# A change to a kernel

A Trainium2 kernel in raw Bass. Each change is traced through the code before it is run; then its result is given, and at the end why.

## The inputs

From the reference program:

~~~python
kernel_name = 'mk_flamingo_gated_d1_seqx_r4_f62d6f'
~~~

The reference program's inputs, by name, type and shape:

~~~text
x: float32 [16, 100, 512]
ctx_2048: float32 [16, 361, 512]
mask_BxS2_bf1: bool [16, 361]
g_xattn: float32 [1]
g_ffn: float32 [1]
L0_xattn_Wq: float32 [512, 512]
L0_xattn_Wk: float32 [512, 128]
L0_xattn_Wv: float32 [512, 128]
L0_xattn_Wo: float32 [512, 512]
L0_ffn_w_gate: float32 [2048, 512]
L0_ffn_w_up: float32 [2048, 512]
L0_ffn_w_down: float32 [512, 2048]
L0_ffn_ln_weight: float32 [2048]
~~~

## The kernel

This version passes the check below. Parts that the changes do not touch are left out, as marked.

~~~python
from contextlib import ExitStack
import concourse.bass as bass
from concourse import mybir
F32 = mybir.dt.float32
F32R = mybir.dt.float32r
BF16 = mybir.dt.bfloat16
U8 = mybir.dt.uint8
U16 = mybir.dt.uint16
ALU = mybir.AluOpType
ACT = mybir.ActivationFunctionType
AX_X = mybir.AxisListType.X
P = 128
B, SQ, D = 16, 100, 512
SK = 361
SKP = SK + 1
CT_BUFS = 3
G, HPG, DH = 4, 4, 32
H = G * HPG
HQ = HPG * SQ
C = D // P
CTW = C * SK + 1
F = 2048
FC = F // P
NJ = F // 512
T = B * SQ
NT, TAIL = T // P, T % P
KT = 121
KT_AT = [0, 120, 240]
KT_USED = [120, 120, 121]
UNITS = len(KT_AT) * G
PAIRS = H // 2
ROWS_S = 3 * DH + 5
# ... lines 33 to 36 left out
QN = WCH * F // QCH
MASKED = float(2 ** 100)
ROUND = float(1.5 * 2 ** 23)
# ... lines 40 to 43 left out
SCORES_AT = {8 + i: (i // 4, 2 * (i % 4)) for i in range(8)}
QK_STEPS = {5: 0, 9: 1, 13: 2}
SLOTS = 4
LATE_SLOT = 3
STEPS = B + 2
# ... lines 49 to 54 stand in the diff
          3: [("t", 2, 11), ("pv", 2, 1)],
          4: [("t", 1, 0)],
          5: [("t", 1, 1), ("t", 1, 2), ("pv", 2, 2)],
          6: [("t", 1, 3)],
          7: []}
def flamingo_block(nc, x, ctx_t, mask, gates, wq, wk, wv, wo, w_ffn, ln_w, alibi_q, alibi_k, eye, out):
# ... lines 61 to 73 left out
    def over(start, *specs):
        got = []
        for name, shape, dt in specs:
            got.append(at(start, name, shape, dt))
            start += size(shape, dt)
        return got, start
# ... lines 80 to 86 left out
    o_t = new("o_t", [P, HPG, T], F32)
# ... lines 88 to 118 left out
    (xl0, xl1, xt0), e = over(r_v, ("xl0", [P, C, HQ], F32R), ("xl1", [P, C, HQ], F32R), ("xt0", [SQ, XG, D], F32))
    assert e <= r_c
    (xh0, xt1), r_x = over(r_p, ("xh0", [P, C, HQ], F32R), ("xt1", [SQ, XG, D], F32))
# ... lines 122 to 124 left out
    nm_q = new("nm_q", [SQ, 2 * H], F32R)
    nm_t = new("nm_t", [2 * H, SQ], F32R)
    row_max = [new(f"row_max{i}", [SQ, H], F32) for i in range(2)]
    inv_sum = new("inv_sum", [P, HQ], F32)
    sum_kept = new("sum_kept", [P, HQ], F32)
# ... lines 130 to 132 left out
    (aq_f,), e = over(r_x, ("aq_f", [ROWS, G, HQ], F32))
    (mask_u, mask_r), e = over(e, ("mask_u", [B, SK], U8), ("mask_r", [B, SK], F32R))
    assert e <= end_all
    (ak_f,), e = over(r_i, ("ak_f", [ROWS, G, SKP], F32))
    assert e <= r_a
    (wo_f, wo_h, wo_l), e = over(
        r_wo, ("wo_f", [P, HPG, D], F32), ("wo_h", [P, HPG, D], F32R), ("wo_l", [P, HPG, D], F32R))
    assert e <= r_i
    (oh, ol), e = over(r_wo, ("oh", [P, HPG, P], F32R), ("ol", [P, HPG, P], F32R))
    (lnw,), e = over(r_i, ("lnw", [P, F], F32))
    assert e <= r_a
    (xb0, xb1, x1_0, x1_1, xd, xq_f, xq, act0, act1, ident_b), e = over(
        r_v, ("xb0", [P, D], F32), ("xb1", [P, D], F32), ("x1_0", [P, D], F32), ("x1_1", [P, D], F32),
# ... lines 146 to 155 stand in the diff
    def cols(n):
        used[0] += n
        assert used[0] <= small.shape[1]
        return small[:, used[0] - n:used[0]]
    gate_in, gate_t = cols(2), cols(2)
    minus_half, minus_round = cols(1), cols(1)
    round_mid, minus_mid = cols(1), cols(1)
    round_up = cols(1)
# ... lines 164 to 172 left out
    f_ssq, f_zmax = cols(2), cols(2)
    f_cc, f_var, f_r, f_f, f_zm, f_ym, f_yi = (cols(1) for _ in range(7))
    f_half = cols(2)
    f_qs, f_dq = [cols(1), cols(1)], [cols(1), cols(1)]
# ... lines 177 to 182 left out
    with ctx:
        def psum(name, shape):
            return ctx.enter_context(nc.psum_tensor(name, shape, F32))
        def sem(name):
            return ctx.enter_context(nc.semaphore(name))
        bank = [psum(f"bank{i}", [P, 512]) for i in range(4)]
        wide = [psum(f"wide{i}", [P, 2, 512]) for i in range(2)]
# ... lines 190 to 223 left out
        s_done, s_maxed = sem("s_done"), sem("s_maxed")
        nm_split, nm_turned, nm_ready, nm_in = sem("nm_split"), sem("nm_turned"), sem("nm_ready"), sem("nm_in")
        st_done, exp_done = sem("st_done"), sem("exp_done")
        pv_done, o_ready = sem("pv_done"), sem("o_ready")
        log_ready, inv_ready, newton_step = sem("log_ready"), sem("inv_ready"), sem("newton_step")
        o_copied = sem("o_copied")
# ... lines 230 to 235 stand in the diff
        xd_ready, scale_step, scales_ready, c_ready = sem("xd_ready"), sem("scale_step"), sem("scales_ready"), sem("c_ready")
        ident_set = sem("ident_set")
        xq_rounded, xq_turned, xq_ready = sem("xq_rounded"), sem("xq_turned"), sem("xq_ready")
        gu_done, silu_done, h_done = sem("gu_done"), sem("silu_done"), sem("h_done")
        sq_done, z_done, zmax_done = sem("sq_done"), sem("z_done"), sem("zmax_done")
        rms_step, rms_sum_set, rms_var_set, rms_set = sem("rms_step"), sem("rms_sum_set"), sem("rms_var_set"), sem("rms_set")
        qs_ready, dq_ready = sem("qs_ready"), sem("dq_ready")
        x1_kept = sem("x1_kept")
        y_rounded = sem("y_rounded")
        y_whole = [sem(f"y_whole{n}") for n in range(2)]
        y_turned = [sem(f"y_turned{n}") for n in range(2)]
        down_done, out_ready = sem("down_done"), sem("out_ready")
        out_stored = [sem(f"out_stored{i}") for i in range(2)]
        def pairs_loop(eng, first, count, step):
            with eng.Fori(0, count // 2) as i:
                for j in range(2):
                    step(i * 2 + (first + j), (first + j) % 2, i + (first + j) // 2)
# ... lines 253 to 258 left out
        def ffn_steps(eng, step):
            for t in range(3):
                step(t, t % 2, t // 2)
# ... lines 262 to 266 left out
        def _(sp):
# ... lines 268 to 332 left out
            def attention_step(b):
# ... lines 334 to 337 left out
                elif b > 2:
                    store_max(b - 1)
                if 2 <= b < B - 2:
                    sp.wait_ge(st_done, (b - 1) * UNITS)
# ... lines 342 to 344 left out
            def load_xb(t, par, rows=P):
                if not (isinstance(t, int) and t < 2):
                    sp.wait_ge(x1_ready, t - 1)
# ... lines 348 to 356 left out
            sp.dma_start(lnw[:, :], ln_w.rearrange("(a n) -> a n", a=1).broadcast_to([P, F])).then_inc(lnw_in, 16)
            def store_out(t, par, rows=P):
                sp.wait_ge(out_ready, t + 1)
                sp.dma_start(out_rows[bass.ds(t * P, rows)], ob[par][0:rows, :]).then_inc(out_stored[par], 16)
# ... lines 361 to 375 stand in the diff
                    load_xb(t + 2, t % 2, P if t + 2 < NT else TAIL)
                if t == 1:
                    sp.wait_ge(pv_done, B * 3)
# ... lines 379 to 385 stand in the diff
        @block.gpsimd
        def _(pool):
            def passed():
                pool.sem_inc(pool_passed, 1)
            def x_rstd(s, par, turn):
                pool.wait_ge(mv_done, (s + 1) * XG)
                passed()
                nc.gpsimd.tensor_scalar(var_eps[par][0:SQ, :], mv[par][0:SQ, 1:2 * XG:2], LN_EPS, None, ALU.add).then_inc(var_set, 1)
                pool.wait_ge(var_set, s + 1)
                nc.gpsimd.tensor_tensor(rstd[par][0:SQ, :], var_eps[par][0:SQ, :],
                                        minus_half[0:SQ, :].broadcast_to([SQ, XG]), ALU.pow).then_inc(rstd_set, 1)
# ... lines 397 to 409 left out
            def quantise(n):
                buf = quant_in[n % 2][:, :]
                pool.wait_ge(quant_loaded[n % 2], (n // 2 + 1) * 16)
                nc.gpsimd.tensor_scalar(buf, buf, w_scale[:, n // 8:n // 8 + 1], ROUND, ALU.mult, ALU.add).then_inc(quant_step, 1)
                pool.wait_ge(quant_step, n * 2 + 1)
                nc.gpsimd.tensor_scalar(buf, buf, ROUND + 1.0, ROUND - 1.0, ALU.min, ALU.max).then_inc(quant_step, 1)
# ... lines 416 to 428 left out
            def ln_rstd(t, rows=P):
                pool.wait_ge(ln_step, t * 2 + 2)
                passed()
                nc.gpsimd.tensor_scalar(f_ve[0:rows], f_mv[0:rows, 1:2], LN_EPS, None, ALU.add).then_inc(f_rstd_set, 1)
                pool.wait_ge(f_rstd_set, t * 2 + 1)
                nc.gpsimd.tensor_tensor(f_rstd[0:rows], f_ve[0:rows], minus_half[0:rows], ALU.pow).then_inc(f_rstd_set, 1)
# ... lines 435 to 440 left out
            def weigh(t, par, blocks, rows=P):
                for j in blocks:
                    if j == 0 and not (isinstance(t, int) and t < 2):
                        pool.wait_ge(y_whole[0], t - 1)
                        pool.wait_ge(y_whole[1], t - 1)
                    pool.wait_ge(h_done, t * NJ + (j + 1))
                    c = slice(512 * j, 512 * j + 512)
                    nc.gpsimd.tensor_tensor(z[par][0:rows, c], h[0:rows, c], lnw[0:rows, c], ALU.mult).then_inc(z_done, 1)
            def y_first(t, par, rows=P):
                pool.wait_ge(y_rounded, t * 2 + 1)
                if not (isinstance(t, int) and t == 0):
                    pool.wait_ge(y_turned[0], t * 16)
                passed()
                nc.gpsimd.tensor_scalar(y_int[0:rows, 0:F // 2], z[par][0:rows, 0:F // 2], -ROUND, 1.0, ALU.add, ALU.mult).then_inc(y_whole[0], 1)
            def rms(t, rows=P):
                pool.wait_ge(rms_sum_set, t + 1)
                passed()
                nc.gpsimd.tensor_scalar(f_var[0:rows], f_cc[0:rows], RMS_EPS, None, ALU.add).then_inc(rms_var_set, 1)
                pool.wait_ge(rms_var_set, t + 1)
                nc.gpsimd.tensor_tensor(f_r[0:rows], f_var[0:rows], minus_half[0:rows], ALU.pow).then_inc(rms_set, 1)
            def keep_x1(t, par, turn, rows=P):
                pool.wait_ge(x1_ready, t + 1)
                if not (isinstance(t, int) and t < 2):
                    pool.wait_ge(out_stored[par], turn * 16)
                passed()
                nc.gpsimd.tensor_copy(ob[par][0:rows, :], x1[par][0:rows, :]).then_inc(x1_kept, 1)
            def ffn_step(t, par, turn, rows=P, ahead=P, ahead2=P):
                weigh(t, par, (0,), rows)
# ... lines 469 to 475 stand in the diff
                weigh(t, par, (2, 3), rows)
                rms(t, rows)
                keep_x1(t, par, turn, rows)
# ... lines 479 to 499 stand in the diff
                return nc.scalar.activation(dst, src, ACT.Identity, scale=scale)
            def x_high(s):
                for c in range(C):
                    act.wait_ge(xt_done, s * C + (c + 1))
                    if c == 0 and s > 1:
                        act.wait_ge(q_done, (s - 1) * HPG)
                    copy_high(xh[s % 2][:, c, :], bank[c][:, 0:HQ]).then_inc(xh_ready, 1)
# ... lines 507 to 513 left out
            def sum_abs(n):
                buf = abs_buffer(n)
                act.wait_ge(abs_loaded[buf], 16 * abs_count(n))
                nc.scalar.activation(abs_bufs[buf][:, :], abs_bufs[buf][:, :], ACT.Abs,
                                     accum_out=w_abs[:, n:n + 1]).then_inc(abs_done, 1)
            def q_high(s, heads):
                for h in heads:
                    act.wait_ge(q_done, s * HPG + (h + 1))
                    if h == 0 and s > 1:
                        act.wait_ge(q_stored[s % 2], 16 * XG * (s // 2))
                    copy_high(qhl[s % 2][:, :, 0, h * SQ:(h + 1) * SQ], bank4[h][:, 0:HQ].rearrange("p (b q) -> p b q", b=XG),
                              scale=float(DH) ** -0.5).then_inc(qh_ready, 1)
# ... lines 526 to 553 left out
            def ctx_step(b):
# ... lines 555 to 559 left out
                copy_high(v_all[:, b, :], bank[2 + b % 2][0:KT, 0:3 * P]).then_inc(v_ready, 1)
                act.wait_ge(k_done, b + 1)
                copy_high(k_all[:, b, 0, :], bank[b % 2][:, 0:SKP]).then_inc(kh_ready, 1)
# ... lines 563 to 566 left out
            def exps(b, *units):
                for j in units:
                    act.wait_ge(st_done, b * UNITS + (j + 1))
                    if j % G == 0 and b > 0:
                        act.wait_ge(pv_done, b * 3 - (2 - j // G))
                    nc.scalar.activation(p_t[:, j, :], bank[j % 2][0:KT, 0:HQ], ACT.Exp).then_inc(exp_done, 1)
            def turned_max(b):
# ... lines 574 to 576 left out
                copy_high(nm_t[:, :], wide[1][0:2 * H, 0, 400:400 + SQ]).then_inc(nm_ready, 1)
            def keep_pv(b):
                act.wait_ge(pv_done, b * 3 + 3)
                if b > 0:
                    act.wait_ge(newton_step, b * 2 - 1)
                nc.scalar.activation(sum_kept[:, :], bank[3][:, 0:HQ], ACT.Identity).then_inc(o_copied, 1)
                nc.scalar.activation(o_t[:, :, b * SQ:(b + 1) * SQ], bank[2][:, 0:HQ].rearrange("p (h q) -> p h q", h=HPG),
                                     ACT.Identity).then_inc(o_copied, 1)
            def log_sums(b):
                act.wait_ge(o_copied, b * 2 + 1)
                if not (isinstance(b, int) and b == 0):
                    act.wait_ge(o_ready, b)
                nc.scalar.activation(log_sum[:, :], sum_kept[:, :], ACT.Ln).then_inc(log_ready, 1)
            def inverse_sums(b):
# ... lines 591 to 598 stand in the diff
                    op = copy_high(oh[:, :, r:r + rows], o_t[:, :, bass.ds(t * P, rows)])
                op.then_inc(oh_ready, 1)
            def xq_round(t, rows=P):
                act.wait_ge(scales_ready, t + 1)
                if not (isinstance(t, int) and t == 0):
                    act.wait_ge(xq_turned, t)
                nc.scalar.activation(xq_f[0:rows, :], xd[0:rows, :], ACT.Identity, bias=round_mid[0:rows],
                                     scale=f_s[0:rows]).then_inc(xq_rounded, 1)
            def xq_out(t, rows=P):
                act.wait_ge(xq_turned, t + 1)
                turned = (wide[1][:, 0, :] if isinstance(t, int) and t == 0 else bank[2][:, :]).bitcast(U16)
                nc.scalar.activation(xq[:, :, 0:rows], turned[:, 0:C * P].rearrange("p (c n) -> p c n", c=C)[:, :, 0:rows],
                                     ACT.Identity, bias=minus_mid).then_inc(xq_ready, 1)
            def attention_step(b):
                if b >= 2:
                    exps(b - 2, 4, 5)
                if b >= 3:
                    log_sums(b - 3)
                    inverse_sums(b - 3)
                if 2 <= b <= B:
                    turned_max(b - 1)
                if b == B + 1:
# ... lines 621 to 633 stand in the diff
            for b in range(B):
                ctx_step(b)
                if b == 12:
                    turned_max(0)
            for b in range(1, STEPS):
                attention_step(b)
                if b == 9:
                    act.wait_ge(wo_in, 16)
                    copy_high(wo_h[:, :, :], wo_f[:, :, :]).then_inc(wo_high, 1)
# ... lines 643 to 650 stand in the diff
                act.wait_ge(gu_done, t * NJ + (j + 1))
                if not (isinstance(t, int) and t == 0 and j < 2):
                    act.wait_ge(h_done, t * NJ + (j - 1))
                nc.scalar.activation(silu_g[j % 2][0:rows, :], wide[j % 2][0:rows, 0, :], ACT.Silu,
                                     scale=f_cg[par][0:rows]).then_inc(silu_done, 1)
            def square(t, n, rows):
                act.wait_ge(h_done, t * NJ + 2 * (n + 1))
                if not (isinstance(t, int) and t == 0 and n == 0):
                    act.wait_ge(sq_done, t * 2 + n)
                if n == 0 and not (isinstance(t, int) and t == 0):
                    act.wait_ge(rms_sum_set, t)
                nc.scalar.activation(sq_junk[0:rows, :], h[0:rows, F // 2 * n:F // 2 * (n + 1)], ACT.Square,
                                     accum_out=f_ssq[0:rows, n:n + 1]).then_inc(sq_done, 1)
            def y_round(t, par, n, rows=P):
                if n == 0:
                    act.wait_ge(qs_ready, t + 1)
                half = z[par][0:rows, F // 2 * n:F // 2 * (n + 1)]
                nc.scalar.activation(half, half, ACT.Identity, bias=round_up[0:rows],
                                     scale=f_qs[par][0:rows]).then_inc(y_rounded, 1)
            def y_second(t, par, rows=P):
                act.wait_ge(y_rounded, t * 2 + 2)
                if not (isinstance(t, int) and t == 0):
# ... lines 673 to 679 stand in the diff
                silu(t, par, 0, rows)
# ... lines 681 to 686 stand in the diff
                square(t, 0, rows)
                if ahead2:
                    o_high(t + 2, ahead2)
                silu(t, par, 2, rows)
                silu(t, par, 3, rows)
                if ahead:
# ... lines 693 to 713 stand in the diff
            nc.vector.memset(minus_round, -ROUND)
            nc.vector.memset(round_mid, ROUND + MIDDLE)
            nc.vector.memset(round_up, ROUND)
# ... lines 717 to 722 left out
            def stats_x(s, par):
                if s > 0:
                    dve.wait_ge(x_in[par], 16 * ((s + 1) // 2))
                for k in range(XG):
                    if s == 0:
                        dve.wait_ge(x_first[k], 16)
                    nc.vector.bn_stats(bn6[par][0:SQ, 6 * k:6 * k + 6], xt[par][:, k, :]).then_inc(bn_done, 1)
                for k in range(XG):
                    dve.wait_ge(bn_done, XG * s + k + 1)
                    nc.vector.bn_aggr(mv[par][0:SQ, 2 * k:2 * k + 2], bn6[par][0:SQ, 6 * k:6 * k + 6]).then_inc(mv_done, 1)
            def norm_x(s, par):
                dve.wait_ge(rstd_set, s + 1)
                for k in range(XG):
                    nc.vector.tensor_scalar(xt[par][:, k, :], xt[par][:, k, :], mv[par][0:SQ, 2 * k:2 * k + 1],
                                            rstd[par][0:SQ, k:k + 1], ALU.subtract, ALU.mult).then_inc(xn_ready, 1)
            def x_low(s):
                for c in range(C):
                    dve.wait_ge(xh_ready, s * C + c + 1)
                    nc.vector.tensor_tensor(xl[s % 2][:, c, :], bank[c][:, 0:HQ], xh[s % 2][:, c, :].bitcast(F32), ALU.subtract).then_inc(xl_ready, 1)
# ... lines 742 to 796 left out
            def largest_scores(b, u):
                dve.wait_ge(s_done, b * PAIRS + (u + 1))
                nc.vector.tensor_reduce(row_max[b % 2][:, 2 * u:2 * u + 2], wide[u % 2][0:SQ, :, 0:SK], AX_X, ALU.max).then_inc(s_maxed, 1)
            def split_max(b):
                dve.wait_ge(s_maxed, b * PAIRS + PAIRS)
                if b > 0:
                    dve.wait_ge(nm_turned, b)
                nc.vector.tensor_scalar(nm_q[:, 0:H], row_max[b % 2][:, :], -1.0, None, ALU.mult).then_inc(nm_split, 1)
                dve.wait_ge(nm_split, b * 2 + 1)
                nc.vector.scalar_tensor_tensor(out=nm_q[:, H:2 * H], in0=row_max[b % 2][:, :], scalar=-1.0,
                                               in1=nm_q[:, 0:H].bitcast(F32), op0=ALU.mult, op1=ALU.subtract).then_inc(nm_split, 1)
            def normalise(b, step):
                if step == 0:
                    dve.wait_ge(inv_ready, b + 1)
                    nc.vector.tensor_tensor(log_sum[:, :], sum_kept[:, :], inv_sum[:, :], ALU.mult).then_inc(newton_step, 1)
                elif step == 1:
                    dve.wait_ge(newton_step, b * 2 + 1)
                    nc.vector.scalar_tensor_tensor(out=log_sum[:, :], in0=log_sum[:, :], scalar=2.0, in1=inv_sum[:, :],
                                                   op0=ALU.subtract, op1=ALU.mult).then_inc(newton_step, 1)
                else:
                    dve.wait_ge(newton_step, b * 2 + 2)
                    o = o_t[:, :, bass.ds(b * SQ, SQ)]
                    nc.vector.scalar_tensor_tensor(out=o, in0=o, scalar=-1.0, in1=log_sum[:, :].rearrange("p (h q) -> p h q", h=HPG),
                                                   op0=ALU.mult, op1=ALU.mult).then_inc(o_ready, 1)
            for b in range(B):
# ... lines 822 to 824 left out
                if b in SCORES_AT:
                    old, first = SCORES_AT[b]
                    for u in range(first, first + 2):
# ... lines 828 to 833 stand in the diff
            for b in range(2, B):
                for u in range(PAIRS):
                    largest_scores(b, u)
                    if b >= 3:
                        for step in NORMALISE_BEHIND.get(u, ()):
                            normalise(b - 3, step)
# ... lines 840 to 843 left out
            def residual(t, par, turn, rows=P):
                r = slice(0, rows)
                dve.wait_ge(wo_done, t + 1)
# ... lines 847 to 853 stand in the diff
                dve.wait_ge(x1_ready, t + 1)
                nc.vector.bn_stats(f_bn[0:rows], x1[par][0:rows, :]).then_inc(ln_step, 1)
            def x1_mean_var(t, rows=P):
                dve.wait_ge(ln_step, t * 2 + 1)
                dve.sem_inc(dve_passed, 1)
                nc.vector.bn_aggr(f_mv[0:rows], f_bn[0:rows]).then_inc(ln_step, 1)
            def center(t, par, rows=P):
                r = slice(0, rows)
                dve.wait_ge(ln_step, t * 2 + 2)
                if not (isinstance(t, int) and t == 0):
                    dve.wait_ge(xq_rounded, t)
                nc.vector.tensor_scalar(xd[r, :], x1[par][r, :], f_mv[r, 0:1], None, ALU.subtract).then_inc(xd_ready, 1)
            def xd_largest(t, rows=P):
                r = slice(0, rows)
                dve.wait_ge(xd_ready, t + 1)
                nc.vector.tensor_reduce(f_am[r], xd[r, :], AX_X, ALU.max, apply_absolute_value=True).then_inc(scale_step, 1)
            def xq_scales(t, par, rows=P):
                r = slice(0, rows)
                dve.wait_ge(f_rstd_set, t * 2 + 2)
                dve.wait_ge(scale_step, t * 3 + 1)
                nc.vector.tensor_scalar(f_amc[r], f_am[r], f_rstd[r], Q_EPS, ALU.mult, ALU.max).then_inc(scale_step, 1)
                dve.wait_ge(scale_step, t * 3 + 2)
                nc.vector.reciprocal(f_inv[r], f_amc[r]).then_inc(scale_step, 1)
                nc.vector.tensor_scalar(f_cg[par][r], f_amc[r], w_g[r], None, ALU.mult).then_inc(c_ready, 1)
                dve.wait_ge(scale_step, t * 3 + 3)
                nc.vector.tensor_scalar(f_s[r], f_inv[r], f_rstd[r], 127.0, ALU.mult, ALU.mult).then_inc(scales_ready, 1)
            def h_factors(t, par, rows=P):
                r = slice(0, rows)
                nc.vector.tensor_scalar(f_c[par][r], f_amc[r], w_u[r], None, ALU.mult).then_inc(c_ready, 1)
                dve.wait_ge(c_ready, t * 3 + 2)
                nc.vector.tensor_scalar(f_c2[par][r], f_c[par][r], f_c[par][r], 1.0 / F, ALU.mult, ALU.mult).then_inc(c_ready, 1)
# ... lines 885 to 891 left out
            def largest(t, par, n, rows=P):
                r = slice(0, rows)
                dve.wait_ge(z_done, t * NJ + 2 * (n + 1))
                nc.vector.tensor_reduce(f_zmax[r, n:n + 1], z[par][r, F // 2 * n:F // 2 * (n + 1)], AX_X, ALU.max,
                                        apply_absolute_value=True).then_inc(zmax_done, 1)
            def mean_square(t, par, rows=P):
                r = slice(0, rows)
                dve.wait_ge(sq_done, t * 2 + 2)
                dve.wait_ge(c_ready, t * 3 + 3)
                nc.vector.tensor_scalar(f_cc[r], f_ssq[r, 0:1], f_ssq[r, 1:2], f_c2[par][r], ALU.add, ALU.mult).then_inc(rms_sum_set, 1)
            def whole_largest(t, rows=P):
                r = slice(0, rows)
                dve.wait_ge(zmax_done, t * 2 + 2)
                nc.vector.tensor_reduce(f_zm[r], f_zmax[r], AX_X, ALU.max).then_inc(rms_step, 1)
            def h_scales(t, par, rows=P):
                r = slice(0, rows)
                n = t * 4
                dve.wait_ge(rms_set, t + 1)
                nc.vector.tensor_scalar(f_f[r], f_r[r], f_c[par][r], None, ALU.mult).then_inc(rms_step, 1)
                dve.wait_ge(rms_step, n + 2)
                nc.vector.tensor_scalar(f_ym[r], f_zm[r], f_f[r], Q_EPS, ALU.mult, ALU.max).then_inc(rms_step, 1)
                dve.wait_ge(rms_step, n + 3)
                nc.vector.reciprocal(f_yi[r], f_ym[r]).then_inc(rms_step, 1)
                nc.vector.tensor_scalar(f_dq[par][r], f_ym[r], w_dg[r], None, ALU.mult).then_inc(dq_ready, 1)
                dve.wait_ge(rms_step, n + 4)
                nc.vector.tensor_scalar(f_qs[par][r], f_yi[r], f_f[r], 127.0, ALU.mult, ALU.mult).then_inc(qs_ready, 1)
            def second_sublayer(t, par, rows=P):
                r = slice(0, rows)
                dve.wait_ge(down_done, t + 1)
                dve.wait_ge(x1_kept, t + 1)
# ... lines 922 to 941 stand in the diff
                whole_largest(t, rows)
                h_scales(t, par, rows)
                if not (isinstance(t, int) and t == 0):
                    second_sublayer(t - 1, 1 - par)
            residual(0, 0, 0)
            x1_stats(0, 0)
            nc.vector.tensor_copy(ident_b[:, :], ident[:, :]).then_inc(ident_set, 1)
            x1_mean_var(0)
            center(0, 0)
# ... lines 951 to 973 stand in the diff
        def _(pe):
            def three_pass(dst, pairs):
                last = len(pairs) * 3 - 1
                n = 0
                for (ah, al), (bh, bl) in pairs:
                    for a, b in ((ah, bh), (al, bh), (ah, bl)):
                        mm = nc.tensor.matmul(dst, a, b, start=(n == 0), stop=(n == last))
                        n += 1
                return mm
            def turn_x(s):
                for c in range(C):
                    for k in range(XG):
# ... lines 986 to 989 left out
                        mm = nc.tensor.transpose(bank[c][:, k * SQ:(k + 1) * SQ], xt[s % 2][:, k, c * P:(c + 1) * P], ident[0:SQ, 0:SQ])
                    mm.then_inc(xt_done, 1)
            def project_q(s, heads):
# ... lines 993 to 995 left out
                for h in heads:
                    if s > 0:
                        pe.wait_ge(ql_ready, HPG * (s - 1) + h + 1)
                    cs = slice(h * P, (h + 1) * P)
# ... lines 1000 to 1008 left out
            def ctx_step(b):
# ... lines 1010 to 1013 left out
                for kt, k0 in enumerate(KT_AT):
                    for c in range(C):
                        mm = nc.tensor.matmul(bank[2 + b % 2][0:KT, kt * P:(kt + 1) * P], tile[:, c * SK + k0:c * SK + k0 + KT],
# ... lines 1017 to 1028 left out
            def scores(b, u):
# ... lines 1030 to 1037 left out
                for k in range(2):
                    g, h = divmod(2 * u + k, HPG)
                    mm = nc.tensor.matmul(wide[u % 2][0:SQ, k, 0:SKP], qs[b % SLOTS][0:ROWS_S, g, h * SQ:(h + 1) * SQ],
# ... lines 1041 to 1053 left out
            def values_and_sums(b, kt):
# ... lines 1055 to 1061 left out
                for g in range(G):
                    mm = nc.tensor.matmul(bank[3][32 * g:32 * g + 32, 0:HQ], ones_keys[0:n, :], p_t[0:n, kt * G + g, :],
# ... lines 1064 to 1068 left out
            def behind(b, u):
                for kind, old, n in BEHIND[u]:
# ... lines 1071 to 1074 left out
                    elif kind == "pv":
# ... lines 1076 to 1080 left out
            for b in range(B):
# ... lines 1082 to 1084 left out
                if b in SCORES_AT:
                    new, first = SCORES_AT[b]
                    for u in range(first, first + 2):
                        scores(new, u)
            for u in range(PAIRS):
                if u > 0:
                    behind(1, u)
            weight_totals()
            for b in range(2, B):
                for u in range(PAIRS):
                    scores(b, u)
                    behind(b, u)
            def attention_out(t, rows=P):
                pe.wait_ge(ol_ready, t + 1)
# ... lines 1099 to 1107 stand in the diff
                pe.wait_ge(xq_rounded, t + 1)
                dst = (wide[1][:, 0, :] if isinstance(t, int) and t == 0 else bank[2][:, :]).bitcast(BF16)
                if isinstance(t, int) and t == 0:
# ... lines 1111 to 1113 left out
                for c in range(C):
                    mm = nc.tensor.transpose(dst[:, c * P:c * P + rows], low[0:rows, 2 * c * P:2 * (c + 1) * P:2], ident_b[0:rows, 0:rows])
                mm.then_inc(xq_turned, 1)
            def gate_up(t, blocks, rows=P):
                for j in blocks:
                    if j == 0:
                        pe.wait_ge(xq_ready, t + 1)
                    if not (isinstance(t, int) and t == 0 and j < 2):
                        pe.wait_ge(h_done, t * NJ + (j - 1))
                    for m in range(2):
                        for c in range(C):
                            mm = nc.tensor.matmul(wide[j % 2][0:rows, m, :], xq[:, c, 0:rows],
                                                  w_q[:, m * C + c, 512 * j:512 * j + 512], start=(c == 0), stop=(c == C - 1))
                    mm.then_inc(gu_done, 1)
            def down(t, n, rows=P):
                if n == 0 and not (isinstance(t, int) and t == 0):
                    pe.wait_ge(out_ready, t)
                pe.wait_ge(y_turned[n], t * 16 + 16)
                for k in range(8 * n, 8 * n + 8):
                    mm = nc.tensor.matmul(bank[1][0:rows, :], yq[:, k, 0:rows], w_q[:, 2 * C + k // 4, (k % 4) * D:(k % 4 + 1) * D],
                                          start=(k == 0), stop=(k == FC - 1))
                if n == 1:
                    mm.then_inc(down_done, 1)
            def ffn_step(t, par, turn, rows=P, ahead=P, ahead2=P):
# ... lines 1138 to 1146 stand in the diff
                if behind:
                    down(t - 1, 0)
                if ahead:
                    turn_xq(t + 1, ahead)
                if behind:
                    down(t - 1, 1)
            behind(B, 0)
            attention_out(0)
            for u in range(1, PAIRS):
                behind(B, u)
            pe.wait_ge(quant_done, QN)
            scores_t(B - 1, 4)
            scores_t(B - 1, 5)
            values_and_sums(B - 1, 0)
# ... lines 1161 to 1172 stand in the diff
                if j == 0:
                    pe.wait_ge(xq_ready, NT + 1)
                pe.wait_ge(h_done, NT * NJ + (j - 1))
                for m in range(2):
                    for c in range(C):
                        for i in range(2):
                            f0 = 512 * (j + 2 * i)
                            mm = nc.tensor.matmul(wide[j][64 * i:64 * i + 64, m, :], xq[:, c, 64 * i:64 * i + 64],
                                                  w_q[:, m * C + c, f0:f0 + 512], start=(c == 0), stop=(c == C - 1),
# ... lines 1182 to 1199 stand in the diff
            ffn_steps(pe, ffn_step)
            gate_up_halves(0)
            gate_up_halves(1)
            swap_halves()
            down(NT - 1, 0)
            down(NT - 1, 1)
            down_halves()
def _constants():
# ... lines 1208 to 1211 left out
    m = np.repeat(slopes[:, None], SQ, 1)
    mq = (m * np.arange(SQ, dtype=np.float32)[None, :]).astype(np.float32)
# ... lines 1214 to 1218 left out
    return rows_q.reshape(5, G, HQ), rows_k.reshape(7, G, SKP), np.eye(P, dtype=np.float32)
# ... lines 1220 to 1249 left out
~~~

## The check

Each version is built for the chip and then run in the instruction-level simulator with its race detector on. The run must end, and the outputs must be finite and agree with the reference within bounds. A version can fail by a data race, a semaphore race, a deadlock, NaN or inf, wrong values, a read of memory that it has not written, or a refusal by the build. The simulator fills memory that was never written with NaN and refuses most reads of bytes that still belong to an earlier tile. The race detector takes semaphore waits and drains, with what follows from them, as order. Queue order serves between TensorE's matmuls and transposes, except in the row-tile case below; on another engine it does not order a compute instruction's write after an earlier compute instruction's read, whatever the distance. It also counts as data races, when nothing orders them, two engines on one PSUM bank and 32-partition quadrant, reads included; two matmuls from different row tiles of one tiling mode into one bank and quadrant; and two Pool instructions in which different Q7 cores both read or both write the same 16 partitions, the cores being counted from each operand's start partition. A wait on an engine's compute instruction covers its earlier compute instructions. Most reads of SBUF or PSUM bytes last written under another tensor's name are refused, padding included.

## Change 1, to the kernel above

~~~diff
--- before.py
+++ after.py
@@ -49,6 +49,7 @@
 STORED_K = 2 * SKP * 4
 QUANT_BYTES = QCH * 2
 NORMALISE_BEHIND = {3: (0, 1), 5: (2,)}
+O_TILES = (2, 3, 4, B)
 BEHIND = {0: [("t", 2, 4), ("t", 2, 5), ("pv", 2, 0), ("turn", 1, 0), ("t", 2, 6), ("t", 2, 7)],
           1: [("t", 2, 8)],
           2: [("t", 2, 9), ("t", 2, 10)],
@@ -146,10 +147,10 @@
         ("xd", [P, D], F32), ("xq_f", [P, D], F32), ("xq", [P, C, P], BF16), ("act0", [P, 512], F32),
         ("act1", [P, 512], F32), ("ident_b", [P, P], BF16))
     assert e <= r_c
-    (h, z0, z1, yq, ob0, ob1, sq_junk, y_int, lnw_halves), e = over(
+    (h, z0, z1, yq, ob0, ob1, sq_junk, y_int, lnw_halves, yq_halves), e = over(
         r_a, ("h", [P, F], F32), ("z0", [P, F], F32), ("z1", [P, F], F32), ("yq", [P, FC, P], BF16),
         ("ob0", [P, D], F32), ("ob1", [P, D], F32), ("sq_junk", [P, F // 2], F32),
-        ("y_int", [P, F], BF16), ("lnw_halves", [P, F // 2], F32))
+        ("y_int", [P, F], BF16), ("lnw_halves", [P, F // 2], F32), ("yq_halves", [P, 8, P], BF16))
     assert e <= end_all
     xb, x1, silu_g, z, ob = [xb0, xb1], [x1_0, x1_1], [act0, act1], [z0, z1], [ob0, ob1]
     used = [0]
@@ -230,6 +231,7 @@
         lnw_in = sem("lnw_in")
         halves_in = sem("halves_in")
         half_sums, halves_swapped = sem("half_sums"), sem("halves_swapped")
+        halves_rounded, halves_whole, halves_turned = sem("halves_rounded"), sem("halves_whole"), sem("halves_turned")
         xb_in = [sem(f"xb_in{i}") for i in range(2)]
         oh_ready, ol_ready, wo_done = sem("oh_ready"), sem("ol_ready"), sem("wo_done")
         x1_ready, ln_step, f_rstd_set = sem("x1_ready"), sem("ln_step"), sem("f_rstd_set")
@@ -361,15 +363,17 @@
             def turn_y(t, rows=P):
                 if not (isinstance(t, int) and t == 0):
                     sp.wait_ge(down_done, t)
-                k = 8 if rows == P else 4
                 for n in range(2):
                     sp.wait_ge(y_whole[n], t + 1)
-                    sp.dma_start_transpose(yq[:, k * n:k * n + k, :],
-                                           y_int[:, P * k * n:P * k * (n + 1)]).then_inc(y_turned[n], 16)
+                    sp.dma_start_transpose(yq[:, 8 * n:8 * n + 8, 0:rows],
+                                           y_int[0:rows, F // 2 * n:F // 2 * (n + 1)]).then_inc(y_turned[n], 16)
             def ffn_step(t, par, turn):
                 load_xb(t + 2, par)
                 turn_y(t)
                 store_out(t, par)
+            def turn_y_halves():
+                sp.wait_ge(halves_whole, 2)
+                sp.dma_start_transpose(yq_halves[:, :, :], y_int[:, 0:F // 2]).then_inc(halves_turned, 16)
             for t in range(NT + 1):
                 rows = P if t < NT else TAIL
                 if t + 2 <= NT:
@@ -379,7 +383,10 @@
                     for i in range(2):
                         sp.dma_start(lnw_halves[64 * i:64 * i + 64, :],
                                      ln_w.rearrange("(a n) -> a n", a=2)[i:i + 1].broadcast_to([64, F // 2])).then_inc(halves_in, 16)
-                turn_y(t, rows)
+                if t < NT:
+                    turn_y(t)
+                if t == NT - 1:
+                    turn_y_halves()
                 store_out(t, t % 2, rows)
             sp.wait_ge(out_stored[0], 16 * 7)
             sp.wait_ge(out_stored[1], 16 * 6)
@@ -469,7 +476,7 @@
                 if not (isinstance(t, int) and t == 0):
                     y_first(t - 1, 1 - par)
                 weigh(t, par, (1,), rows)
-                if ahead:
+                if ahead and not (isinstance(t, int) and t == 0):
                     ln_rstd(t + 1, ahead)
                 if ahead2:
                     o_low(t + 2, ahead2)
@@ -479,21 +486,16 @@
             o_low(0)
             ln_rstd(0)
             o_low(1)
+            ln_rstd(1)
             pool.wait_ge(lnw_in, 16)
-            def weigh_halves(j):
-                pool.wait_ge(h_done, NT * NJ + (j + 1))
-                c = slice(512 * j, 512 * j + 512)
-                nc.gpsimd.tensor_tensor(z[0][:, c], h[:, c], lnw_halves[:, c], ALU.mult).then_inc(z_done, 1)
             ffn_steps(pool, ffn_step)
-            pool.wait_ge(halves_in, 32)
-            weigh_halves(0)
             y_first(NT - 1, 1)
-            weigh_halves(1)
             rms(NT)
             keep_x1(NT, 0, 6, TAIL)
-            pool.wait_ge(y_rounded, NT * 2 + 1)
+            pool.wait_ge(halves_rounded, 1)
             pool.wait_ge(y_turned[0], NT * 16)
-            nc.gpsimd.tensor_scalar(y_int[:, 0:512], z[0][:, 0:512], -ROUND, 1.0, ALU.add, ALU.mult).then_inc(y_whole[0], 1)
+            passed()
+            nc.gpsimd.tensor_scalar(y_int[:, 0:512], z[0][:, 0:512], -ROUND, 1.0, ALU.add, ALU.mult).then_inc(halves_whole, 1)
         @block.scalar
         def _(act):
             def copy_high(dst, src, scale=1.0):
@@ -591,8 +593,8 @@
                 act.wait_ge(log_ready, b + 1)
                 nc.scalar.activation(inv_sum[:, :], log_sum[:, :], ACT.Exp, scale=-1.0).then_inc(inv_ready, 1)
             def o_high(t, rows=P):
-                if isinstance(t, int) and t < 2:
-                    act.wait_ge(o_ready, 2 if t == 0 else B)
+                if isinstance(t, int) and t < 4:
+                    act.wait_ge(o_ready, O_TILES[t])
                 if not (isinstance(t, int) and t == 0):
                     act.wait_ge(wo_done, t)
                 for r in range(0, P, rows):
@@ -621,13 +623,15 @@
                     xq_round(0)
                 if b >= 2:
                     exps(b - 2, 6, 7)
+                if b == B:
+                    o_high(1)
                 if b == B + 1:
                     xq_out(0)
                 if b >= 2:
                     exps(b - 2, 8, 9, 10, 11)
                 if b <= B:
                     exps(b - 1, 0, 1, 2)
-                if b >= 2:
+                if 2 <= b <= B:
                     keep_pv(b - 2)
                 if b <= B:
                     exps(b - 1, 3)
@@ -643,8 +647,6 @@
                 if b == B - 2:
                     act.wait_ge(wo_low, 1)
                     o_high(0)
-            log_sums(B - 1)
-            inverse_sums(B - 1)
             def silu(t, par, j, rows=P):
                 if j == 0:
                     act.wait_ge(c_ready, t * 3 + 1)
@@ -673,7 +675,6 @@
                     act.wait_ge(y_turned[1], t * 16)
                 nc.scalar.activation(y_int[0:rows, F // 2:F], z[par][0:rows, F // 2:F], ACT.Identity,
                                      bias=minus_round[0:rows]).then_inc(y_whole[1], 1)
-            o_high(1)
             nc.scalar.preload_act_table_set("silu_and_others")
             def ffn_step(t, par, turn, rows=P, ahead=P, ahead2=P):
                 behind = not (isinstance(t, int) and t == 0)
@@ -681,6 +682,8 @@
                 if behind:
                     y_round(t - 1, 1 - par, 0)
                 silu(t, par, 1, rows)
+                if not behind:
+                    keep_pv(B - 1)
                 if behind:
                     y_round(t - 1, 1 - par, 1)
                     y_second(t - 1, 1 - par)
@@ -693,21 +696,23 @@
                     xq_round(t + 1, ahead)
                     xq_out(t + 1, ahead)
                 square(t, 1, rows)
+            def square_halves(j):
+                act.wait_ge(h_done, NT * NJ + (j + 1))
+                if j == 0:
+                    act.wait_ge(sq_done, NT * 2)
+                    act.wait_ge(rms_sum_set, NT)
+                c = slice(512 * j, 512 * j + 512)
+                nc.scalar.activation(sq_junk[:, c], h[:, c], ACT.Square, accum_out=f_ssq[:, j:j + 1]).then_inc(half_sums, 1)
             ffn_steps(act, ffn_step)
             silu(NT, 0, 0)
             y_round(NT - 1, 1, 0)
             silu(NT, 0, 1)
+            square_halves(0)
+            square_halves(1)
             y_round(NT - 1, 1, 1)
             y_second(NT - 1, 1)
-            act.wait_ge(h_done, NT * NJ + 2)
-            nc.scalar.activation(sq_junk[:, :], h[:, 0:F // 2], ACT.Square, accum_out=f_half[:, 0:1]).then_inc(half_sums, 1)
             act.wait_ge(qs_ready, NT + 1)
-            for n in range(2):
-                c = slice(512 * n, 512 * n + 512)
-                nc.scalar.activation(z[0][:, c], z[0][:, c], ACT.Identity, bias=round_up, scale=f_qs[0]).then_inc(y_rounded, 1)
-            act.wait_ge(y_rounded, NT * 2 + 2)
-            act.wait_ge(y_turned[1], NT * 16)
-            nc.scalar.activation(y_int[:, 512:1024], z[0][:, 512:1024], ACT.Identity, bias=minus_round).then_inc(y_whole[1], 1)
+            nc.scalar.activation(z[0][:, 0:512], z[0][:, 0:512], ACT.Identity, bias=round_up, scale=f_qs[0]).then_inc(halves_rounded, 1)
         @block.vector
         def _(dve):
             nc.vector.memset(minus_half, -0.5)
@@ -828,6 +833,12 @@
                         largest_scores(old, u)
                 if b == 11:
                     split_max(0)
+            def normalise_last():
+                dve.wait_ge(o_copied, B * 2)
+                nc.vector.reciprocal(inv_sum[:, :], sum_kept[:, :]).then_inc(newton_step, 1)
+                dve.wait_ge(newton_step, B * 2 - 1)
+                o = o_t[:, :, (B - 1) * SQ:B * SQ]
+                nc.vector.tensor_tensor(o, o, inv_sum[:, :].rearrange("p (h q) -> p h q", h=HPG), ALU.mult).then_inc(o_ready, 1)
             split_max(1)
             weight_sums()
             weight_scales()
@@ -847,7 +858,7 @@
                 dve.wait_ge(xb_in[par], turn * 16 + (32 if isinstance(t, int) and t == NT else 16))
                 if not (isinstance(t, int) and t < 2):
                     dve.wait_ge(x1_kept, t - 1)
-                product = wide[0][:, 0, :] if isinstance(t, int) and t == 0 else bank[0][:, :]
+                product = wide[t][:, t, :] if isinstance(t, int) and t < 2 else bank[0][:, :]
                 nc.vector.scalar_tensor_tensor(out=x1[par][r, :], in0=product[r, :], scalar=gate_t[r, 0:1], in1=xb[par][r, :],
                                                op0=ALU.mult, op1=ALU.add).then_inc(x1_ready, 1)
             def x1_stats(t, par, rows=P):
@@ -922,20 +933,23 @@
                 nc.vector.scalar_tensor_tensor(out=ob[par][r, :], in0=bank[1][r, :], scalar=f_dq[par][r], in1=ob[par][r, :],
                                                op0=ALU.mult, op1=ALU.add).then_inc(out_ready, 1)
             def ffn_step(t, par, turn, rows=P, ahead=P, ahead2=P):
+                first = isinstance(t, int) and t == 0
                 by_up(t, 0, rows)
                 by_up(t, 1, rows)
-                if ahead:
+                if first:
+                    normalise_last()
+                if ahead and not first:
                     residual(t + 1, 1 - par, (t + 1) // 2 if isinstance(t, int) else turn + par, ahead)
                     x1_stats(t + 1, 1 - par, ahead)
                     x1_mean_var(t + 1, ahead)
                     center(t + 1, 1 - par, ahead)
                     xd_largest(t + 1, ahead)
                 by_up(t, 2, rows)
-                if ahead:
+                if ahead and not first:
                     xq_scales(t + 1, 1 - par, ahead)
                 largest(t, par, 0, rows)
                 by_up(t, 3, rows)
-                if ahead:
+                if ahead and not first:
                     h_factors(t + 1, 1 - par, ahead)
                 mean_square(t, par, rows)
                 largest(t, par, 1, rows)
@@ -951,23 +965,50 @@
             xd_largest(0)
             xq_scales(0, 0)
             h_factors(0, 0)
-            for b in range(B - 3, B):
-                for step in range(3):
-                    normalise(b, step)
+            for step in range(3):
+                normalise(B - 3, step)
+            residual(1, 1, 0)
+            x1_stats(1, 1)
+            x1_mean_var(1)
+            for step in range(3):
+                normalise(B - 2, step)
+            center(1, 1)
+            xd_largest(1)
+            xq_scales(1, 1)
+            h_factors(1, 1)
+            def weigh_halves(j):
+                dve.wait_ge(h_done, NT * NJ + (j + 1))
+                if j == 0:
+                    dve.wait_ge(halves_in, 32)
+                    dve.wait_ge(y_whole[0], NT - 1)
+                    dve.wait_ge(y_whole[1], NT - 1)
+                c = slice(512 * j, 512 * j + 512)
+                nc.vector.tensor_tensor(z[0][:, c], h[:, c], lnw_halves[:, c], ALU.mult).then_inc(z_done, 1)
             def halves_joined():
                 dve.wait_ge(z_done, NT * NJ + 2)
                 nc.vector.tensor_reduce(f_half[:, 1:2], z[0][:, 0:F // 2], AX_X, ALU.max, apply_absolute_value=True).then_inc(half_sums, 1)
+                dve.wait_ge(half_sums, 3)
+                nc.vector.tensor_tensor(f_half[:, 0:1], f_ssq[:, 0:1], f_ssq[:, 1:2], ALU.add).then_inc(half_sums, 1)
                 dve.wait_ge(halves_swapped, 1)
-                dve.wait_ge(half_sums, 2)
                 nc.vector.tensor_tensor(f_ssq[:, 0:1], f_half[:, 0:1], bank[3][:, 0:1], ALU.add).then_inc(half_sums, 1)
                 nc.vector.tensor_tensor(f_zm, f_half[:, 1:2], bank[3][:, 1:2], ALU.max).then_inc(rms_step, 1)
-                dve.wait_ge(half_sums, 3)
+                dve.wait_ge(half_sums, 5)
                 nc.vector.tensor_scalar(f_cc, f_ssq[:, 0:1], f_c2[0], None, ALU.mult).then_inc(rms_sum_set, 1)
+            def round_halves():
+                c = slice(512, 1024)
+                dve.wait_ge(qs_ready, NT + 1)
+                nc.vector.tensor_scalar(z[0][:, c], z[0][:, c], f_qs[0], ROUND, ALU.mult, ALU.add).then_inc(halves_rounded, 1)
+                dve.wait_ge(halves_rounded, 2)
+                dve.wait_ge(y_turned[0], NT * 16)
+                nc.vector.tensor_scalar(y_int[:, c], z[0][:, c], -ROUND, 1.0, ALU.add, ALU.mult).then_inc(halves_whole, 1)
             ffn_steps(dve, ffn_step)
             by_up(NT, 0)
+            weigh_halves(0)
             by_up(NT, 1)
+            weigh_halves(1)
             halves_joined()
             h_scales(NT, 0)
+            round_halves()
             second_sublayer(NT - 1, 1)
             second_sublayer(NT, 0, TAIL)
         @block.tensor
@@ -1099,9 +1140,11 @@
                 if isinstance(t, int) and t == 0:
                     pe.wait_ge(wo_low, 1)
                     pe.wait_ge(s_maxed, B * PAIRS)
+                elif isinstance(t, int) and t == 1:
+                    pe.wait_ge(s_maxed, B * PAIRS)
                 else:
                     pe.wait_ge(x1_ready, t)
-                dst = wide[0][:, 0, :] if isinstance(t, int) and t == 0 else bank[0][:, :]
+                dst = wide[t][:, t, :] if isinstance(t, int) and t < 2 else bank[0][:, :]
                 three_pass(dst[0:rows, :], [((oh[:, h, 0:rows], ol[:, h, 0:rows]), (wo_h[:, h, :], wo_l[:, h, :]))
                                                 for h in range(HPG)]).then_inc(wo_done, 1)
             def turn_xq(t, rows=P):
@@ -1138,9 +1181,7 @@
                 behind = not (isinstance(t, int) and t == 0)
                 if behind:
                     gate_up(t, (0, 1), rows)
-                else:
-                    pe.wait_ge(exp_done, B * UNITS)
-                if ahead:
+                if ahead and behind:
                     attention_out(t + 1, ahead)
                 gate_up(t, (2,), rows)
                 gate_up(t, (3,), rows)
@@ -1161,12 +1202,14 @@
             scores_t(B - 1, 6)
             scores_t(B - 1, 7)
             turn_xq(0)
+            attention_out(1)
             scores_t(B - 1, 8)
             scores_t(B - 1, 9)
             values_and_sums(B - 1, 1)
             gate_up(0, (0,))
             scores_t(B - 1, 10)
             scores_t(B - 1, 11)
+            pe.wait_ge(x1_ready, 2)
             gate_up(0, (1,))
             values_and_sums(B - 1, 2)
             def gate_up_halves(j):
@@ -1182,18 +1225,18 @@
                                                   tile_position=(0, 64 * i))
                 mm.then_inc(gu_done, 1)
             def swap_halves():
-                pe.wait_ge(half_sums, 2)
+                pe.wait_ge(half_sums, 4)
                 for i in range(2):
                     mm = nc.tensor.matmul(bank[3][64 * i:64 * i + 64, 0:2], ident[:, 64 - 64 * i:128 - 64 * i], f_half[:, 0:2],
                                           start=True, stop=True, tile_position=(0, 64 * i))
                 mm.then_inc(halves_swapped, 1)
             def down_halves():
                 pe.wait_ge(out_ready, NT)
+                pe.wait_ge(halves_turned, 16)
                 for k in range(8):
-                    pe.wait_ge(y_turned[k // 4], NT * 16 + 16)
                     for i in range(2):
                         f = 8 * i + k
-                        mm = nc.tensor.matmul(bank[1][0:TAIL, :], yq[:, k, 64 * i:64 * i + 64],
+                        mm = nc.tensor.matmul(bank[1][0:TAIL, :], yq_halves[:, k, 64 * i:64 * i + 64],
                                               w_q[:, 2 * C + f // 4, (f % 4) * D:(f % 4 + 1) * D],
                                               start=(k + i == 0), stop=(k + i == 8))
                 mm.then_inc(down_done, 1)
~~~

### Trace

1. Hunks in order.
- Constants: `O_TILES = (2, 3, 4, B)`.
- SBUF: `yq_halves` [P, 8, P] BF16 added after `lnw_halves` (2048 B per partition).
- Semaphores: `halves_rounded`, `halves_whole`, `halves_turned`.
- SP: `turn_y` always full size; `turn_y_halves` added at t = NT-1.
- Pool: `ln_rstd(1)` moved ahead of the FFN; `weigh_halves` removed; the last rounding waits on `halves_rounded`.
- ACT: `o_high` waits changed; `o_high(1)` moved to b = B; last log and exponential removed; `keep_pv(B-1)` moved into `ffn_step(0)`; `square_halves` added; only columns 0:512 are rounded.
- DVE: `normalise_last`, tile 1's residual and scales moved early, `weigh_halves`, new `halves_joined`, `round_halves`.
- PE: `attention_out(1)` into `wide[1][:, 1, :]`; `exp_done` wait dropped; `swap_halves` waits for 4; `down_halves` reads `yq_halves`.

2. Sizes: T = 1600, NT = 12, TAIL = 64. Does `O_TILES` cover each tile? Tile 0 holds tokens 0–127 (batches 0 and 1, `o_ready` 2); tile 1 holds 128–255 (batches 1 and 2, 3); tile 2 holds 256–383 (batches 2 and 3, 4); tile 3 waits for all 16, and later tiles follow it. Enough.

3. Does the early `o_high(1)` deadlock? It waits `wo_done` 1. PE issues `attention_out(0)` after `behind(B, 0)`, whose scores need `exps(14, 4..5)` and earlier; ACT has issued those, and 6 and 7, before `o_high(1)`. `s_maxed` 128 comes from the DVE loop, which needs `normalise(12)` and so `inverse_sums(12)` at ACT's b = 15. No cycle.

4. DVE now runs `normalise(13)`, `residual(1)`, `normalise(14)`, `center(1)`. `log_sums(14)` wants `o_ready` 14 (`normalise(13)`); `keep_pv(14)` wants `newton_step` 27 (the same). `xq_round(0)` follows on ACT, then PE's `turn_xq(0)` and `attention_out(1)`, then `wo_done` 2 frees `residual(1)`. The chain runs forward.

5. Is `wide[1][:, 1, :]` safe? The two 512-column halves are separate 2 KiB banks. `attention_out(1)` waits `s_maxed` 128, so the score readers are finished. `gate_up(0, (1,))` overwrites it after `pe.wait_ge(x1_ready, 2)`, which follows `residual(1)`'s read.

6. Single-buffered statistics. `xd_largest(1)` rewrites `f_am` after scale_step 2 was waited; `f_inv` and `f_s` are rewritten after `center(1)` waits `xq_rounded` 1. `f_rstd` is rewritten by Pool after `ln_step` 4, which follows `wo_done` 2, hence `xq_rounded` 1, hence `scales_ready` 1. `f_mv` is rewritten after `f_rstd_set` 2 and `xd_ready` 1. All ordered.

7. The dropped `pe.wait_ge(exp_done, B * UNITS)`: who next writes banks 0 to 2? `attention_out(2)` follows `gate_up(1, (0, 1))`, which waits `xq_ready` 2, an ACT increment after every exp. `turn_xq(1)` writes bank 2 after `xq_rounded` 2, after `keep_pv(15)` on ACT. These close it.

8. `normalise_last`: `o_copied` reaches 32. `newton_step` is 30 after `normalise(14)`, so the reciprocal makes 31 and `B * 2 - 1` = 31 matches. `keep_pv(15)` waits 29, the last read of `sum_kept`. `o_ready` becomes 16, before `o_high(3)` needs it. The product equals the old Newton form in value.

9. Tail start. `weigh_halves(0)` waits `y_whole` 11 on both halves, so z[0]'s readers for t = 10 are done; DVE takes `z_done` from 48 to 50 after `largest(11, 1)` waited 48. `square_halves` waits `sq_done` 24 and `rms_sum_set` 12, so `sq_junk` and `f_ssq` are free.

10. `half_sums`: two increments from ACT and one from the DVE maximum. Can the wait for 3 be met by a different mixture? Only three increments can exist before it, so it needs all; the sum makes 4, PE waits 4, and the next DVE add makes 5. The mixture is harmless here. `rms_step` reaches 49 with `f_zm`, so `h_scales(12)` finds 50 at n + 2.

11. The same question for `halves_rounded`. ACT, after `qs_ready` 13, rounds `z[0][:, 0:512]` with `.then_inc(halves_rounded, 1)`. DVE, in `round_halves` after the same `qs_ready` 13, rounds `z[0][:, 512:1024]` with `.then_inc(halves_rounded, 1)`. Nothing printed orders these two: ACT does not wait for the DVE increment, and DVE waits for 2 only after issuing its own.

12. Pool does `pool.wait_ge(halves_rounded, 1)` and then reads `z[0][:, 0:512]`, ACT's half. With DVE first, the value is 1 and Pool may go on while ACT is still writing that half. Does another Pool wait close it? `y_turned[0]` ≥ 192 follows `turn_y(11)`'s first half, which SP issues on `y_whole[0]` 12, set by Pool's own `y_first`. That says nothing about ACT's final activation. `rms(NT)` needs `rms_sum_set` 13 and `keep_x1` needs `x1_ready` 13, both earlier than the rounding. `passed()` only increments. The wait stays open: two unordered increments can each meet it, and the Pool read is then unordered with the ACT write.

13. Is the order forced in practice? ACT has `y_round(11, 1, 1)` and `y_second(11)` ahead, each with waits, while DVE goes straight from `h_scales` to `round_halves`. Either can be first.

14. Remaining places. DVE's `y_int[:, 512:1024]` write waits `halves_rounded` 2 and `y_turned[0]` 192, which covers the transpose that read columns 0:1024. SP's `halves_whole` 2 needs both increments. `turn_y_halves` precedes `store_out(11)`, but `round_halves` precedes `second_sublayer(11)` on DVE, so no cycle. `down_halves` waits `halves_turned` 16. The space total behind `end_all` lies in omitted lines.

15. Weighing: slots, counts and bank use close on the printed lines. The one open fault is `pool.wait_ge(halves_rounded, 1)`, met by either ACT's or DVE's increment. It also implies a data race on `z[0][:, 0:512]`, but the ambiguous wait itself comes first and does not depend on which engine wins. The forecast is a semaphore race.

Verdict before the run: it fails with a semaphore race (chance of passing: 6 in 100).

### Result

The version failed with a semaphore race.

~~~text
SemaphoreRace: Pool (I-1095) waits for semaphore $182 halves_rounded >= 1, which can be met by DVE (I-3561) (incremented it to 1) and also by Activation (I-2312) (incremented it to 2): on hardware the wait may pass after either.
~~~

## Trying a fix

Steps 11 and 12 of the trace already found this fault. The message's Pool wait is `pool.wait_ge(halves_rounded, 1)`; I-3561 is DVE's rounding of columns 512:1024 and I-2312 is ACT's rounding of 0:512. A repair must let only ACT's increment meet Pool's wait.

~~~diff
--- before.py
+++ after.py
@@ -233,4 +233,5 @@
         half_sums, halves_swapped = sem("half_sums"), sem("halves_swapped")
         halves_rounded, halves_whole, halves_turned = sem("halves_rounded"), sem("halves_whole"), sem("halves_turned")
+        halves_scaled = sem("halves_scaled")
         xb_in = [sem(f"xb_in{i}") for i in range(2)]
         oh_ready, ol_ready, wo_done = sem("oh_ready"), sem("ol_ready"), sem("wo_done")
@@ -998,6 +999,6 @@
                 c = slice(512, 1024)
                 dve.wait_ge(qs_ready, NT + 1)
-                nc.vector.tensor_scalar(z[0][:, c], z[0][:, c], f_qs[0], ROUND, ALU.mult, ALU.add).then_inc(halves_rounded, 1)
-                dve.wait_ge(halves_rounded, 2)
+                nc.vector.tensor_scalar(z[0][:, c], z[0][:, c], f_qs[0], ROUND, ALU.mult, ALU.add).then_inc(halves_scaled, 1)
+                dve.wait_ge(halves_scaled, 1)
                 dve.wait_ge(y_turned[0], NT * 16)
                 nc.vector.tensor_scalar(y_int[:, c], z[0][:, c], -ROUND, 1.0, ALU.add, ALU.mult).then_inc(halves_whole, 1)
~~~

`halves_rounded` now has one increment, ACT's, and the new `halves_scaled` has one, DVE's, so each wait names its producer. DVE's second instruction reads only the columns that DVE rounded, so it needs nothing from ACT. The other mixed counts, `half_sums` at 3 and `halves_whole` at 2, wait for every increment possible by then. One more semaphore should fit. The remaining risk is a second fault behind this one, perhaps in the early tile 1 work or in omitted layout lines. Chance of passing: 82 in 100.

The patched version passed the check.

The run confirms that one semaphore per producer closes the ambiguous wait; it was not run on a chip. The patch cures the fault, gives up nothing of the change and leaves no other place to mend. Two slips: "must let only ACT's increment meet Pool's wait" is too strong, since a Pool wait for 2 would cover both; and "The other mixed counts" omits `z_done`, whose wait for 50 takes Pool's 48 and DVE's 2.

## Why change 1 failed

The rule comes from the message: a wait must not be satisfiable by different increments that nothing orders.

In the kernel before the change both rounding halves were ACT instructions counted on `y_rounded`, and its value `NT * 2 + 1` could come only from that engine's first half.

A chip could be harmed: the Trainium skill's architecture page says that engines synchronise only through semaphores, so Pool could subtract `ROUND` from values not yet rounded and feed them to `y_int` (not run).

The trace in hindsight. Steps 11 and 12 decided it.

Step 13 is false in "each with waits": `y_round` waits only `if n == 0`, so `y_round(NT - 1, 1, 1)` has no wait; `y_second` has them. The conclusion that either engine may be first does not need it. Step 8's "equals" is too strong: one Newton step on the exponential of the negated logarithm only approximates the reciprocal, so the two forms agree closely and not exactly.

Recounted and sound: 12 tiles, `newton_step` 31, `o_copied` 32, `z_done` 50, `half_sums` 3, 4 and 5, `rms_step` 50, `y_turned[0]` 192. The race on `z[0][:, 0:512]` that step 15 named is absent from the patched version. Its pass under the check also settles the space total that step 14 left open.

To carry over. When work that one engine counted on a semaphore is split between two engines, check every wait below the full total: a partial count no longer says which engine's part is done, unless each increment that the wait does not count is ordered after the wait or after the increments that it counts. `half_sums` at 3 and at 4 is safe in that way.
